# A change to a kernel

A Trainium2 kernel in Tile for eight cores. Each change is traced through the code before it is run; then its result is given, and at the end why.

## The inputs

From the reference program:

~~~python
kernel_name = 'mk_decoder_postln_d1_seqx_r4_af7456'
~~~

The reference program's inputs, by name, type and shape, before any split over the cores:

~~~text
x: bfloat16 [4, 512, 512]
ctx_1024: bfloat16 [4, 512, 256]
L0_attn_Wqkv_w: bfloat16 [4096, 512]
L0_attn_Wqkv_b: bfloat16 [4096]
L0_attn_lambda_q1: bfloat16 [128]
L0_attn_lambda_k1: bfloat16 [128]
L0_attn_lambda_q2: bfloat16 [128]
L0_attn_lambda_k2: bfloat16 [128]
L0_attn_subln_w: bfloat16 [256]
L0_attn_out_w: bfloat16 [512, 2048]
L0_attn_out_b: bfloat16 [512]
L0_xattn_in_proj_w: bfloat16 [512, 256]
L0_xattn_conv_w: bfloat16 [512, 1, 4]
L0_xattn_conv_b: bfloat16 [512]
L0_xattn_x_proj_w: bfloat16 [48, 512]
L0_xattn_dt_proj_w: bfloat16 [512, 16]
L0_xattn_dt_proj_b: bfloat16 [512]
L0_xattn_A_log: bfloat16 [512, 16]
L0_xattn_D: bfloat16 [512]
L0_ffn_sw1: bfloat16 [256, 512]
L0_ffn_swg: bfloat16 [256, 512]
L0_ffn_sw2: bfloat16 [512, 256]
L0_ffn_rw1: bfloat16 [16, 256, 128]
L0_ffn_rwg: bfloat16 [16, 256, 128]
L0_ffn_rw2: bfloat16 [16, 128, 256]
L0_ffn_Wg: bfloat16 [16, 512]
L0_ffn_Wdown: bfloat16 [128, 512]
L0_ffn_Wup: bfloat16 [512, 128]
L0_ffn_biases: bfloat16 [16]
~~~

## The kernel

This version passes the check below. Lines that stand in the diff are not repeated here, as marked.

~~~python
import math
import concourse.bass as bass
import concourse.tile as tile
# ... lines 4 to 11 stand in the diff
ET = mybir.EngineType
P = 128
LI = 0.8 - 0.6 * math.exp(-0.3)
EPS = 1e-5
SCALE = 128 ** -0.5
def input_shard_spec():
    b = ("core_a", "core_b")
    return {
        "x": (b, None, None),
        "ctx_1024": (b, None, None),
        "L0_attn_out_w": (None, "hbm"),
        "L0_xattn_dt_proj_w": ("hbm", None),
        "L0_xattn_dt_proj_b": ("hbm",),
        "L0_xattn_A_log": ("hbm", None),
        "L0_xattn_D": ("hbm",),
    }
def kernel(tc, ins, outs):
    nc = tc.nc
    out = outs[0]
    x, ctx = ins["x"], ins["ctx_1024"]
    Wqkv, bqkv = ins["L0_attn_Wqkv_w"], ins["L0_attn_Wqkv_b"]
    pid = nc.partition_id()
    hf = pid % 2
    oh = 1 - hf
    from contextlib import ExitStack
    st = ExitStack()
# ... lines 38 to 46 stand in the diff
        ipT = T([P, 2, 512], BF, "ipT")
        xpT = T([P, 4, 48], BF, "xpT")
        owT = T([P, 8, 512], BF, "owT")
        tr = nc.sync.dma_start_transpose
        ipw = ins["L0_xattn_in_proj_w"]
        xpw = ins["L0_xattn_x_proj_w"]
        tr(out=ctxT[:], in_=ctx[0])
        tr(out=ipT[:, :, 0:256], in_=ipw[bass.ds(hf * 256, 256), :])
        tr(out=ipT[:, :, 256:512], in_=ipw[bass.ds(oh * 256, 256), :])
        tr(out=xpT[:, 0:2, :], in_=xpw[:, bass.ds(hf * 256, 256)])
        tr(out=xpT[:, 2:4, :], in_=xpw[:, bass.ds(oh * 256, 256)])
        tr(out=xT[:], in_=x[0])
# ... lines 59 to 65 stand in the diff
        wgT = T([P, 4, 16], BF, "wgT")
        sw2T = T([P, 2, 512], BF, "sw2T")
        wuT = T([P, 1, 512], BF, "wuT")
# ... lines 69 to 83 stand in the diff
        ld(out=rows[0:8, :], in_=r2(bqkv[bass.ds(hf * 1024, 1024)]))
        ld(out=rows[8:12, :], in_=r2(bqkv[bass.ds(hf * 512 + 2048, 512)]))
        cb = ins["L0_xattn_conv_b"]
        ld(out=rows[12:14, :], in_=r2(cb[bass.ds(hf * 256, 256)]))
        ld(out=rows[14:16, :], in_=r2(cb[bass.ds(oh * 256, 256)]))
        ld(out=rows[16:18, :], in_=r2(ins["L0_xattn_dt_proj_b"][:]))
        ld(out=rows[18:20, :], in_=r2(ins["L0_xattn_D"][:]))
        ld(out=rows[20:22, :], in_=r2(ins["L0_attn_subln_w"][:]))
        cwt = T([P, 4, 4], BF, "cwt")
        cw = ins["L0_xattn_conv_w"].rearrange("d o k -> d (o k)")
        ld(out=cwt[:, 0:2, :], in_=cw[bass.ds(hf * 256, 256), :].rearrange("(t p) k -> p t k", p=P))
        ld(out=cwt[:, 2:4, :], in_=cw[bass.ds(oh * 256, 256), :].rearrange("(t p) k -> p t k", p=P))
        alog = T([P, 2, 16], BF, "alog")
        ld(out=alog[:], in_=ins["L0_xattn_A_log"].rearrange("(t p) n -> p t n", p=P))
        dtw = T([P, 2, 16], BF, "dtw")
        ld(out=dtw[:], in_=ins["L0_xattn_dt_proj_w"].rearrange("(t p) n -> p t n", p=P))
        bv = T([1, 512], BF, "bv")
        ld(out=bv[:], in_=bqkv[bass.ds(hf * 512 + 3072, 512)].unsqueeze(0))
# ... lines 102 to 138 stand in the diff
        pc = PM([P, 22], BF)
        nc.tensor.transpose(pc[:], rows[:], ident[0:22, 0:22])
        nc.vector.tensor_copy(cols[:], pc[:])
        dtwT = T([16, 2, P], BF, "dtwT")
        for t in range(2):
            pc = PM([16, P], BF)
            nc.tensor.transpose(pc[:], dtw[:, t, :], ident[:])
            nc.vector.tensor_copy(dtwT[:, t, :], pc[:])
        diagD = T([P, 2, P], BF, "diagD")
        for t in range(2):
# ... lines 149 to 162 stand in the diff
            nc.scalar.activation(u[:, t, :], pt[:], AF.Silu, bias=cols[:, 12 + t:13 + t])
        pt = PM([48, 512])
        for t in range(4):
            nc.tensor.matmul(pt[:], xpT[:, t, :], u[:, t, :], start=(t == 0), stop=(t == 3))
# ... lines 167 to 180 stand in the diff
            pt = PM()
            nc.tensor.matmul(pt[:], dtwT[:, t, :], xdbl[0:16, :], start=True, stop=True)
            nc.scalar.activation(dt_[:, t, :], pt[:], AF.Softplus, bias=cols[:, 16 + t:17 + t])
            nc.vector.tensor_tensor(du[:, t, :], dt_[:, t, :], u[:, t, :], op=ALU.mult)
        An = T([P, 2, 16], F32, "An")
        nc.scalar.activation(An[:], alog[:], AF.Exp)
        nc.vector.tensor_scalar(An[:], An[:], -1.0, None, op0=ALU.mult)
        lp = T([P, 2, P], F32, "lp")
        for k in range(2):
            nc.vector.tensor_tensor(lp[:, k, :], lamv[:, 2 * k, :], lamv[:, 2 * k + 1, :], op=ALU.mult)
        ls = T([P, 2], F32, "ls")
        nc.vector.reduce_sum(ls[:], lp[:], axis=AX.X)
        le = T([P, 2], F32, "le")
        nc.scalar.activation(le[:], ls[:], AF.Exp)
        lam = T([P, 2], F32, "lam")
# ... lines 196 to 209 stand in the diff
        for i in range(4):
            pt = PM()
            for c in range(4):
                nc.tensor.matmul(pt[:], xT[:, c, i * P:(i + 1) * P], wq[:, c, 1536:2048], start=(c == 0), stop=False)
# ... lines 214 to 223 stand in the diff
                n = 4 * g + k
# ... lines 225 to 265 stand in the diff
            W = (i + 1) * P
            mx = wk.tile([P, 8], BF, name="mx")
            for m in range(8):
                kk = 8 + (m // 4) * 2 + m % 2
                sp = ps.tile([P, 512], F32, name="sp")
                nc.tensor.matmul(sp[:, 0:W], qk[:, m, i * P:(i + 1) * P], qk[:, kk, 0:W], start=True, stop=False)
                nc.tensor.matmul(sp[:, i * P:W], ident[:], cmask[:], start=False, stop=True)
                nc.vector.reduce_max(mx[:, m:m + 1], sp[:, 0:W], axis=AX.X)
            pc = PM([8, P], BF)
            nc.tensor.transpose(pc[:], mx[:], ident[:])
            mT = wk.tile([8, P], BF, name="mT")
            nc.vector.tensor_copy(mT[:], pc[:])
            return mT
        def attn_fin(i, ost, ssq):
# ... lines 280 to 289 stand in the diff
                    nc.tensor.matmul(pt[:, hh, :], ost[:, hh, eb * P:(eb + 1) * P], dg[:, hh, :], start=True, stop=True)
                nc.vector.tensor_scalar(oT[:, eb], pt[:], subl[:, eb:eb + 1], None, op0=ALU.mult)
# ... lines 292 to 302 stand in the diff
                me = logical_to_physical_core_id(arm.logical)
                pe = logical_to_physical_core_id(arm.logical - r + (r ^ 1))
                pa = PhysicalAddress.from_phys(pe)
                cc.remote_dma(dst(r % 2), src(r % 2), remote_sem=sem, pid=pa.pnc, routing_id=pa.rid, dma_engine_mask=get_dma_mask_from_physical(me, pe))
        def send_tile(i):
            pair_send(lambda h: recvP[:, i, :], lambda h: psb[:, i, :], cc.sems[i])
            cc.wait_inc(cc.sems[i], 16, acquire=[recvP[:, i, :]])
        def send_y():
# ... lines 311 to 330 stand in the diff
            mv = wp.tile([P, 2], F32, name=nm + "mv")
            nc.vector.bn_aggr(mv[:], bs[:])
            rs = wp.tile([P, 1], F32, name=nm + "rs")
# ... lines 334 to 365 stand in the diff
        mvo = p2.tile([P, 2, 2], F32, name="mvo")
        rso = p2.tile([P, 2], F32, name="rso")
        nc.vector.tensor_copy(mvo[:], mvs[:, bass.ds(hf * 2, 2), :])
# ... lines 369 to 395 stand in the diff
                nc.tensor.matmul(pt[:, 0:16], x2T[:, c, s * P:(s + 1) * P], wgT[:, c, :], start=(c == 0), stop=(c == 3))
            pr = w2.tile([P, 16], F32, name="pr")
            nc.scalar.activation(pr[:], pt[:, 0:16], AF.Exp, scale=-1.0)
            nc.vector.tensor_scalar(pr[:], pr[:], 1.0, None, op0=ALU.add)
            nc.vector.reciprocal(pr[:], pr[:])
            sl = w2.tile([P, 16], F32, name="sl")
            nc.vector.tensor_tensor(sl[:], pr[:], gbias[:], op=ALU.add)
            m8 = w2.tile([P, 8], F32, name="m8")
            nc.vector.max(m8[:], sl[:])
            rp = w2.tile([P, 16], F32, name="rp")
            nc.vector.match_replace(out=rp[:], in_to_replace=m8[:], in_values=sl[:], imm_value=-1e30)
            nc.vector.tensor_tensor(rp[:], rp[:], sl[:], op=ALU.not_equal)
            nc.vector.tensor_tensor(pr[:], pr[:], rp[:], op=ALU.mult)
# ... lines 409 to 423 stand in the diff
            u_ = w2.tile([P, 2, 256], BF, name="u_", bufs=3)
            e = nc.gpsimd if k % 2 else nc.vector
            e.tensor_tensor(u_[:].rearrange("p a b -> p (a b)"), t_[:], r_[:], op=ALU.mult)
            return u_
        gp = pA.tile([P, 512], F32, name="gp", tag="g")
        hp = pA.tile([P, 512], F32, name="hp", tag="h")
        for blk in range(2):
            for c in range(4):
                nc.tensor.matmul(gp[:, blk * 256:(blk + 1) * 256], swgT[:, c, blk * P:(blk + 1) * P], x2T[:, c, :], start=(c == 0), stop=(c == 3))
            for c in range(4):
                nc.tensor.matmul(hp[:, blk * 256:(blk + 1) * 256], sw1T[:, c, blk * P:(blk + 1) * P], x2T[:, c, :], start=(c == 0), stop=(c == 3))
        u_ = glu(gp[:], hp[:], 0)
        for s in range(2):
            for blk in range(2):
                nc.tensor.matmul(pout[:, s, :], u_[:, blk, s * P:(s + 1) * P], sw2T[:, blk, :], start=(blk == 0), stop=False)
        for e in range(16):
            if e % 2 == 0:
# ... lines 441 to 447 stand in the diff
            for blk in range(2):
                sl_ = slice(e * 256 + blk * P, e * 256 + (blk + 1) * P)
                nc.tensor.matmul(gp[:, blk * 256:(blk + 1) * 256], rwgT[:, 0, sl_], xlT[:], start=True, stop=True)
                nc.tensor.matmul(hp[:, blk * 256:(blk + 1) * 256], rw1T[:, 0, sl_], xw[:, e % 2, :], start=True, stop=True)
            u_ = glu(gp[:], hp[:], e)
            for blk in range(2):
                nc.tensor.matmul(accT[:], rw2T[:, blk, e * P:(e + 1) * P], u_[:, blk, :], start=(e == 0 and blk == 0), stop=(e == 15 and blk == 1))
        aT = p2.tile([P, 256], BF, name="aT")
        nc.scalar.activation(aT[:], accT[:], AF.Copy)
        fin = p2.tile([P, 2, 512], F32, name="fin")
        res = p2.tile([P, 2, 512], BF, name="res")
        for s in range(2):
            nc.tensor.matmul(pout[:, s, :], aT[:, s * P:(s + 1) * P], wuT[:, 0, :], start=False, stop=True)
# ... lines 461 to 470 stand in the diff
~~~

## The check

Each version is built for the chip and then run in the instruction-level simulator with its race detector on. The run must end, and the outputs must be finite and agree with the reference within bounds. A version can fail by a data race, a semaphore race, a deadlock, NaN or inf, wrong values, a read of memory that it has not written, or a refusal by the build. The simulator fills memory that was never written with NaN and refuses most reads of bytes that still belong to an earlier tile. Tile gives a tile its slot at its first write; tiles of one tag take their slots in the order in which the code first writes them, while other ready work may be reordered; a deadlock over slots is found when the kernel is built.

## Change 1, to the kernel above

~~~diff
--- before.py
+++ after.py
@@ -4,8 +4,7 @@
 from concourse import mybir
 from concourse.libnrt import get_dma_mask_from_physical, logical_to_physical_core_id, PhysicalAddress
 from concourse.masks import make_identity, make_causal_mask
-from concourse.kernels.custom_comms.mesh import tile_mesh_allgather_device
-F32, BF = mybir.dt.float32, mybir.dt.bfloat16
+F32, BF, FH = mybir.dt.float32, mybir.dt.bfloat16, mybir.dt.float16
 AF = mybir.ActivationFunctionType
 ALU = mybir.AluOpType
 AX = mybir.AxisListType
@@ -38,9 +37,12 @@
     st2 = ExitStack()
     with st:
         cp = st.enter_context(tc.sbuf_pool(name="cp", bufs=1))
+        ph1 = ExitStack()
         dp = st.enter_context(tc.tile_pool(name="dp", bufs=1, space=bass.MemoryType.DRAM))
+        c1 = ph1.enter_context(tc.sbuf_pool(name="c1", bufs=1))
+        C1 = {"xT", "wq", "ctxT", "ipT", "xpT", "Bb", "Cb", "qk", "vt", "dt_", "du", "u", "lp", "lamv", "bv", "rows"}
         def T(shape, dt, name):
-            return cp.tile(shape, dt, name=name)
+            return (c1 if name in C1 else cp).tile(shape, dt, name=name, tag=name)
         xT = T([P, 4, 512], BF, "xT")
         wq = T([P, 4, 2048], BF, "wq")
         ctxT = T([P, 2, 512], BF, "ctxT")
@@ -59,7 +61,6 @@
         tr(out=wq[:, :, 0:1024], in_=Wqkv[bass.ds(hf * 1024, 1024), :])
         tr(out=wq[:, :, 1024:1536], in_=Wqkv[bass.ds(hf * 512 + 2048, 512), :])
         tr(out=wq[:, :, 1536:2048], in_=Wqkv[bass.ds(hf * 512 + 3072, 512), :])
-        tr(out=owT[:], in_=ins["L0_attn_out_w"][:, :])
         swgT = T([P, 4, 256], BF, "swgT")
         sw1T = T([P, 4, 256], BF, "sw1T")
         wdT = T([P, 4, 128], BF, "wdT")
@@ -69,15 +70,17 @@
         rwgT = T([P, 1, 4096], BF, "rwgT")
         rw1T = T([P, 1, 4096], BF, "rw1T")
         rw2T = T([P, 2, 2048], BF, "rw2T")
-        tr(out=swgT[:], in_=ins["L0_ffn_swg"][:, :])
-        tr(out=sw1T[:], in_=ins["L0_ffn_sw1"][:, :])
-        tr(out=wdT[:], in_=ins["L0_ffn_Wdown"][:, :])
-        tr(out=wgT[:], in_=ins["L0_ffn_Wg"][:, :])
-        tr(out=rwgT[:], in_=ins["L0_ffn_rwg"].rearrange("e h l -> (e h) l"))
-        tr(out=rw1T[:], in_=ins["L0_ffn_rw1"].rearrange("e h l -> (e h) l"))
-        tr(out=rw2T[:], in_=ins["L0_ffn_rw2"].rearrange("e l h -> (e l) h"))
-        tr(out=sw2T[:], in_=ins["L0_ffn_sw2"][:, :])
-        tr(out=wuT[:], in_=ins["L0_ffn_Wup"][:, :])
+        def late_loads():
+            tr(out=owT[:], in_=ins["L0_attn_out_w"][:, :])
+            tr(out=swgT[:], in_=ins["L0_ffn_swg"][:, :])
+            tr(out=sw1T[:], in_=ins["L0_ffn_sw1"][:, :])
+            tr(out=wdT[:], in_=ins["L0_ffn_Wdown"][:, :])
+            tr(out=wgT[:], in_=ins["L0_ffn_Wg"][:, :])
+            tr(out=rwgT[:], in_=ins["L0_ffn_rwg"].rearrange("e h l -> (e h) l"))
+            tr(out=rw1T[:], in_=ins["L0_ffn_rw1"].rearrange("e h l -> (e h) l"))
+            tr(out=rw2T[:], in_=ins["L0_ffn_rw2"].rearrange("e l h -> (e l) h"))
+            tr(out=sw2T[:], in_=ins["L0_ffn_sw2"][:, :])
+            tr(out=wuT[:], in_=ins["L0_ffn_Wup"][:, :])
         ld = nc.scalar.dma_start
         rows = T([22, P], BF, "rows")
         r2 = lambda ap: ap.rearrange("(a b) -> a b", b=P)
@@ -102,37 +105,37 @@
         lamv = T([P, 4, P], BF, "lamv")
         for k, nm in enumerate(("lambda_q1", "lambda_k1", "lambda_q2", "lambda_k2")):
             ld(out=lamv[:, k, :], in_=ins["L0_attn_" + nm][:].partition_broadcast(P))
-        outb = T([P, 512], BF, "outb")
-        ld(out=outb[:], in_=ins["L0_attn_out_b"][:].partition_broadcast(P))
+        outb = T([1, 512], BF, "outb")
+        ld(out=outb[:], in_=ins["L0_attn_out_b"][:].unsqueeze(0))
         gbias = T([P, 16], BF, "gbias")
         ld(out=gbias[:], in_=ins["L0_ffn_biases"][:].partition_broadcast(P))
-        xr = T([P, 4, 512], BF, "xr")
+        xr = c1.tile([P, 4, 512], BF, name="xr")
         ld(out=xr[:], in_=x[0].rearrange("(s p) d -> p s d", p=P))
+        nc.vector.tensor_scalar(outb[:], outb[:], 0.5, None, op0=ALU.mult)
         ident = T([P, P], BF, "ident")
         make_identity(nc, ident[:])
+        identh = T([P, P], FH, "identh")
+        nc.vector.tensor_copy(identh[:], ident[:])
         cmask = T([P, P], BF, "cmask")
         make_causal_mask(nc, cmask[:], mask_val=-1e30)
         epsc = T([P, 1], F32, "epsc")
         nc.vector.memset(epsc[:], EPS)
         onesr = T([1, P], BF, "onesr")
         nc.vector.memset(onesr[:], 1.0)
-        zr = T([1, 512], BF, "zr")
-        nc.vector.memset(zr[:], 0.0)
         sel16 = T([16, 16, P], BF, "sel16")
         nc.vector.tensor_copy(sel16[:], ident[0:16, 0:16].unsqueeze(2).to_broadcast([16, 16, P]))
         nsel = T([8, 8, P], BF, "nsel")
         nc.vector.tensor_scalar(nsel[:], sel16[0:8, 0:8, :], -1.0, None, op0=ALU.mult)
-        dgc = T([P, 4, 4, P], BF, "dgc")
+        pm = ph1.enter_context(tc.psum_pool(name="pm", bufs=2))
+        ps = ph1.enter_context(tc.psum_pool(name="ps", bufs=2))
+        po_ = ph1.enter_context(tc.psum_pool(name="po", bufs=3))
+        py = ph1.enter_context(tc.psum_pool(name="py", bufs=1))
+        wk = ph1.enter_context(tc.sbuf_pool(name="wk", bufs=2))
+        mb = ph1.enter_context(tc.sbuf_pool(name="mb", bufs=2))
+        dgc = mb.tile([P, 4, 4, P], BF, name="dgc", tag="dA")
         for t in range(4):
             for k in range(4):
                 nc.gpsimd.tensor_scalar(dgc[:, t, k, :], ident[:], cwt[:, t, k:k + 1], None, op0=ALU.mult)
-        ph1 = ExitStack()
-        pm = ph1.enter_context(tc.psum_pool(name="pm", bufs=2))
-        ps = ph1.enter_context(tc.psum_pool(name="ps", bufs=2))
-        po_ = ph1.enter_context(tc.psum_pool(name="po", bufs=1))
-        py = ph1.enter_context(tc.psum_pool(name="py", bufs=1))
-        wk = ph1.enter_context(tc.sbuf_pool(name="wk", bufs=2))
-        mb = ph1.enter_context(tc.sbuf_pool(name="mb", bufs=2))
         def PM(shape=(P, 512), dt=F32):
             return pm.tile(list(shape), dt, name="pmt", tag="pmt")
         cols = T([P, 22], F32, "cols")
@@ -149,14 +152,14 @@
             nc.vector.tensor_scalar(diagD[:, t, :], ident[:], cols[:, 18 + t:19 + t], None, op0=ALU.mult)
         subl = T([P, 2], F32, "subl")
         nc.vector.tensor_scalar(subl[:], cols[:, 20:22], 1.0 - LI, None, op0=ALU.mult)
-        xin = T([P, 4, 515], BF, "xin")
+        xin = mb.tile([P, 4, 515], FH, name="xin", tag="dA")
         nc.vector.memset(xin[:, :, 0:3], 0.0)
-        u = T([P, 4, 512], BF, "u")
+        u = T([P, 4, 512], FH, "u")
         for t in range(4):
             pt = PM()
             for c in range(2):
                 nc.tensor.matmul(pt[:], ipT[:, c, t * P:(t + 1) * P], ctxT[:, c, :], start=(c == 0), stop=(c == 1))
-            nc.vector.tensor_copy(xin[:, t, 3:515], pt[:])
+            nc.scalar.activation(xin[:, t, 3:515], pt[:], AF.Copy)
             pt = PM()
             for k in range(4):
                 nc.tensor.matmul(pt[:], dgc[:, t, k, :], xin[:, t, k:k + 512], start=(k == 0), stop=(k == 3))
@@ -167,14 +170,13 @@
         xdbl = T([48, 512], BF, "xdbl")
         nc.vector.tensor_copy(xdbl[:], pt[:])
         bcd = dp.tile([32, 512], BF, name="bcd")
-        nc.scalar.dma_start(out=bcd[:], in_=xdbl[16:48, :])
-        BC = []
-        for g in range(4):
-            bt = mb.tile([P, 4, 512], BF, name="Bt", bufs=3)
-            ct = mb.tile([P, 4, 512], BF, name="Ct", bufs=2)
-            nc.gpsimd.dma_start(out=bt[:], in_=bcd[4 * g:4 * g + 4, :].partition_broadcast(P))
-            nc.gpsimd.dma_start(out=ct[:], in_=bcd[16 + 4 * g:20 + 4 * g, :].partition_broadcast(P))
-            BC.append((bt, ct))
+        nc.sync.dma_start(out=bcd[:], in_=xdbl[16:48, :])
+        Bb = T([P, 16, 512], BF, "Bb")
+        Cb = T([P, 16, 512], BF, "Cb")
+        for lo, hi in ((0, 2), (2, 4), (4, 8), (8, 12), (12, 16)):
+            nc.sync.dma_start(out=Bb[:, lo:hi, :], in_=bcd[lo:hi, :].partition_broadcast(P))
+            nc.sync.dma_start(out=Cb[:, lo:hi, :], in_=bcd[16 + lo:16 + hi, :].partition_broadcast(P))
+        late_loads()
         dt_ = T([P, 2, 512], F32, "dt_")
         du = T([P, 2, 512], BF, "du")
         for t in range(2):
@@ -196,14 +198,14 @@
         nc.vector.memset(lam[:, 0:1], 1.0)
         nc.vector.tensor_tensor(lam[:, 1:2], le[:, 1:2], le[:, 0:1], op=ALU.subtract)
         nc.vector.tensor_scalar(lam[:, 1:2], lam[:, 1:2], -LI, None, op0=ALU.add)
-        qk = T([P, 12, 512], BF, "qk")
-        vt = T([P, 4, 2, 260], BF, "vt")
+        qk = T([P, 12, 512], FH, "qk")
+        vt = T([P, 4, 2, 260], FH, "vt")
         nc.gpsimd.memset(vt[:, :, :, 256:257], 1.0)
         for m in range(12):
             pt = PM()
             for c in range(4):
                 nc.tensor.matmul(pt[:], wq[:, c, m * P:(m + 1) * P], xT[:, c, :], start=(c == 0), stop=(c == 3))
-            if m % 2:
+            if m % 3 != 2:
                 nc.scalar.activation(qk[:, m, :], pt[:], AF.Identity, bias=cols[:, m:m + 1])
             else:
                 nc.vector.tensor_scalar(qk[:, m, :], pt[:], cols[:, m:m + 1], None, op0=ALU.add)
@@ -214,10 +216,10 @@
             nc.tensor.matmul(pt[:], onesr[:], bv[:], start=False, stop=True)
             nc.scalar.activation(vt[:, i, :, 0:256], pt[:].rearrange("p (g e) -> p g e", g=2), AF.Identity)
         yps = {}
-        ysb = T([P, 2, 2, 256], BF, "ysb")
+        ysb = T([P, 2, 2, 256], FH, "ysb")
         def mamba_chunk(t, g):
             if g == 0:
-                yps[t] = py.tile([P, 512], F32, name="yps%d" % t)
+                yps[t] = py.tile([P, 512], F32, name="yps")
                 nc.tensor.matmul(yps[t][:], diagD[:, t, :], u[:, t, :], start=True, stop=False)
             dA = mb.tile([P, 4, 512], F32, name="dA")
             for k in range(4):
@@ -225,41 +227,42 @@
                 nc.scalar.activation(dA[:, k, :], dt_[:, t, :], AF.Exp, scale=An[:, t, n:n + 1])
             nc.gpsimd.memset(dA[:, :, 0:1], 0.0)
             dB = mb.tile([P, 4, 512], BF, name="dB")
-            nc.gpsimd.tensor_tensor(dB[:], BC[g][0][:], du[:, t, :].unsqueeze(1).to_broadcast([P, 4, 512]), op=ALU.mult)
-            h = mb.tile([P, 4, 512], BF, name="h")
+            nc.gpsimd.tensor_tensor(dB[:], Bb[:, 4 * g:4 * g + 4, :], du[:, t, :].unsqueeze(1).to_broadcast([P, 4, 512]), op=ALU.mult)
+            h = mb.tile([P, 4, 512], BF, name="h", bufs=3)
             nc.vector.tensor_tensor_scan(h[:].rearrange("p a b -> p (a b)"), dA[:].rearrange("p a b -> p (a b)"), dB[:].rearrange("p a b -> p (a b)"), 0.0, op0=ALU.mult, op1=ALU.add)
-            hC = mb.tile([P, 4, 512], BF, name="hC")
+            hC = h
             e = nc.gpsimd if g % 2 else nc.vector
-            e.tensor_tensor(hC[:], h[:], BC[g][1][:], op=ALU.mult)
+            e.tensor_tensor(hC[:], h[:], Cb[:, 4 * g:4 * g + 4, :], op=ALU.mult)
             for k in range(4):
                 nc.tensor.matmul(yps[t][:], ident[:], hC[:, k, :], start=False, stop=(g == 3 and k == 3))
             if g == 3:
                 nc.vector.tensor_copy(ysb[:, :, t, :], yps[t][:].rearrange("p (h l) -> p h l", h=2))
-        psb = T([P, 4, 512], BF, "psb")
+        psb = T([P, 4, 512], FH, "psb")
         def attn_head(i, hh, ost, ssq, mT):
             g = hh // 2
             W = (i + 1) * P
-            po = po_.tile([P, 2, 512], F32, name="po")
+            pj = []
             for j in range(2):
                 m = hh * 2 + j
                 kk = 8 + g * 2 + j
                 sp = ps.tile([P, 512], F32, name="sp")
+                nc.tensor.matmul(sp[:, 0:W].rearrange("p (a b) -> p a b", b=P), nsel[:, m, :], mT[:].unsqueeze(1).to_broadcast([8, i + 1, P]), start=True, stop=False)
                 for jj in range(i + 1):
-                    o_ = sp[:, jj * P:(jj + 1) * P]
-                    nc.tensor.matmul(o_, qk[:, kk, jj * P:(jj + 1) * P], qk[:, m, i * P:(i + 1) * P], start=True, stop=False)
-                    if jj == i:
-                        nc.tensor.matmul(o_, cmask[:], ident[:], start=False, stop=False)
-                    nc.tensor.matmul(o_, nsel[:, m, :], mT[:], start=False, stop=True)
-                pT = wk.tile([P, 512], BF, name="pT", bufs=3)
+                    nc.tensor.matmul(sp[:, jj * P:(jj + 1) * P], qk[:, kk, jj * P:(jj + 1) * P], qk[:, m, i * P:(i + 1) * P], start=False, stop=False)
+                nc.tensor.matmul(sp[:, i * P:W], cmask[:], ident[:], start=False, stop=True)
+                pT = wk.tile([P, 512], FH, name="pT", bufs=3)
                 nc.scalar.activation(pT[:, 0:W], sp[:, 0:W], AF.Exp, scale=SCALE)
+                po = po_.tile([P, 512], F32, name="po")
+                pj.append(po)
                 for jj in range(i + 1):
-                    nc.tensor.matmul(po[:, j, 0:257], pT[:, jj * P:(jj + 1) * P], vt[:, jj, g, 0:257], start=(jj == 0), stop=(jj == i))
+                    nc.tensor.matmul(po[:, 0:257], pT[:, jj * P:(jj + 1) * P], vt[:, jj, g, 0:257], start=(jj == 0), stop=(jj == i))
             rr = wk.tile([P, 2], F32, name="rr")
-            nc.vector.reciprocal(rr[:], po[:, :, 256])
+            for j in range(2):
+                nc.vector.reciprocal(rr[:, j:j + 1], pj[j][:, 256:257])
             nc.vector.tensor_tensor(rr[:], rr[:], lam[:], op=ALU.mult)
             t1 = wk.tile([P, 256], F32, name="t1")
-            nc.scalar.activation(t1[:], po[:, 0, 0:256], AF.Copy, scale=rr[:, 0:1])
-            nc.vector.scalar_tensor_tensor(ost[:, hh, :], po[:, 1, 0:256], rr[:, 1:2], t1[:], op0=ALU.mult, op1=ALU.add)
+            nc.scalar.activation(t1[:], pj[0][:, 0:256], AF.Copy, scale=rr[:, 0:1])
+            nc.vector.scalar_tensor_tensor(ost[:, hh, :], pj[1][:, 0:256], rr[:, 1:2], t1[:], op0=ALU.mult, op1=ALU.add)
             jk = wk.tile([P, 256], BF, name="jk")
             nc.scalar.activation(jk[:], ost[:, hh, :], AF.Square, accum_out=ssq[:, hh:hh + 1])
         def attn_max(i):
@@ -280,10 +283,10 @@
             rst = wk.tile([P, 4], F32, name="rst")
             nc.scalar.activation(rst[:], ssq[:], AF.Ln, scale=1.0 / 256, bias=epsc[:])
             nc.scalar.activation(rst[:], rst[:], AF.Exp, scale=-0.5)
-            dg = wk.tile([P, 4, P], BF, name="dg")
+            dg = wk.tile([P, 4, P], FH, name="dg")
             for hh in range(4):
                 nc.vector.tensor_scalar(dg[:, hh, :], ident[:], rst[:, hh:hh + 1], None, op0=ALU.mult)
-            oT = wk.tile([P, 2, 4, P], BF, name="oT")
+            oT = wk.tile([P, 2, 4, P], FH, name="oT")
             for eb in range(2):
                 pt = PM([P, 4, P])
                 for hh in range(4):
@@ -292,11 +295,13 @@
             pt = PM()
             for hh in range(4):
                 for eb in range(2):
-                    nc.tensor.matmul(pt[:], oT[:, eb, hh, :], owT[:, hh * 2 + eb, :], start=(hh + eb == 0), stop=(hh == 3 and eb == 1))
+                    nc.tensor.matmul(pt[:], oT[:, eb, hh, :], owT[:, hh * 2 + eb, :], start=(hh + eb == 0), stop=False)
+            nc.tensor.matmul(pt[:], onesr[:], outb[:], start=False, stop=True)
             nc.scalar.activation(psb[:, i, :], pt[:], AF.Copy)
-        recvP = T([P, 4, 512], BF, "recvP")
-        yfull = T([P, 4, 256], BF, "yfull")
-        cc = st2.enter_context(tc.collective(replica_groups=[list(range(8))], shared_outs=[recvP[:], yfull[:]], sems=5, alternate_barrier_sems=True))
+        recvP = T([P, 4, 512], FH, "recvP")
+        yfull = T([P, 4, 256], FH, "yfull")
+        gat = dp.tile([8, 2, P, 512], BF, name="gat")
+        cc = st2.enter_context(tc.collective(replica_groups=[list(range(8))], shared_outs=[recvP[:], yfull[:], gat[:]], sems=7, alternate_barrier_sems=True))
         def pair_send(dst, src, sem):
             for arm in tc.SwitchCoreId([ET.Pool], n=128):
                 r = arm.logical % 8
@@ -311,20 +316,6 @@
             pair_send(lambda h: yfull[:, 2 * h:2 * h + 2, :], lambda h: ysb[:, 1 - h], cc.sems[4])
             cc.wait_inc(cc.sems[4], 16, acquire=[yfull[:]])
             nc.vector.tensor_copy(yfull[:, bass.ds(hf * 2, 2), :], ysb[:, bass.ds(hf, 1), :, :].rearrange("p a t l -> p (a t) l"))
-        chunks = [(t, g) for g in range(4) for t in range(2)]
-        ci = 0
-        for i in (3, 1, 2, 0):
-            mamba_chunk(*chunks[ci]); ci += 1
-            mT = attn_max(i)
-            ost = wk.tile([P, 4, 256], BF, name="ost")
-            ssq = wk.tile([P, 4], F32, name="ssq")
-            for hh in range(4):
-                if hh == 2:
-                    mamba_chunk(*chunks[ci]); ci += 1
-                attn_head(i, hh, ost, ssq, mT)
-            attn_fin(i, ost, ssq)
-            send_tile(i)
-        send_y()
         def ln_stats(src, wp, nm):
             bs = wp.tile([P, 6], F32, name=nm + "bs")
             nc.vector.bn_stats(bs[:], src)
@@ -334,32 +325,54 @@
             nc.scalar.activation(rs[:], mv[:, 1:2], AF.Ln, bias=epsc[:])
             nc.scalar.activation(rs[:], rs[:], AF.Exp, scale=-0.5)
             return mv, rs
+        late = c1.tile([P, 4, 1024], F32, name="late", tag="wq")
+        pre, x1h, sg = late[:, :, 0:512], late[:, :, 512:768], late[:, :, 768:1024]
+        mvs = T([P, 4, 2], F32, "mvs")
+        rss = T([P, 4], F32, "rss")
+        def pre_tile(i):
+            nc.gpsimd.tensor_tensor(pre[:, i, :], xr[:, i, :], psb[:, i, :], op=ALU.add)
+        def ln1_tile(i):
+            nc.vector.tensor_tensor(pre[:, i, :], pre[:, i, :], recvP[:, i, :], op=ALU.add)
+            bs = wk.tile([P, 6], F32, name="l1bs")
+            nc.vector.bn_stats(bs[:], pre[:, i, :])
+            nc.vector.bn_aggr(mvs[:, i, :], bs[:])
+            nc.scalar.activation(rss[:, i:i + 1], mvs[:, i, 1:2], AF.Ln, bias=epsc[:])
+            nc.scalar.activation(rss[:, i:i + 1], rss[:, i:i + 1], AF.Exp, scale=-0.5)
+            nc.vector.tensor_scalar(x1h[:, i, :], pre[:, i, bass.ds(hf * 256, 256)], mvs[:, i, 0:1], rss[:, i:i + 1], op0=ALU.subtract, op1=ALU.mult)
+            nc.scalar.activation(sg[:, i, :], x1h[:, i, :], AF.Exp, scale=-1.0)
+            nc.vector.tensor_scalar(sg[:, i, :], sg[:, i, :], 1.0, None, op0=ALU.add)
+            nc.vector.reciprocal(sg[:, i, :], sg[:, i, :])
+            nc.gpsimd.tensor_tensor(sg[:, i, :], sg[:, i, :], x1h[:, i, :], op=ALU.mult)
+        chunks = [(t, g) for t in range(2) for g in range(4)]
+        ci = 0
+        order = (3, 1, 2, 0)
+        mts = {}
+        mts[3] = attn_max(3)
+        for oi, i in enumerate(order):
+            mamba_chunk(*chunks[ci]); ci += 1
+            mT = mts[i]
+            ost = wk.tile([P, 4, 256], FH, name="ost")
+            ssq = wk.tile([P, 4], F32, name="ssq")
+            for hh in range(4):
+                if hh == 2:
+                    if oi < 3:
+                        mts[order[oi + 1]] = attn_max(order[oi + 1])
+                    mamba_chunk(*chunks[ci]); ci += 1
+                    if oi > 0:
+                        ln1_tile(order[oi - 1])
+                attn_head(i, hh, ost, ssq, mT)
+            if oi == 3:
+                send_y()
+            attn_fin(i, ost, ssq)
+            pre_tile(i)
+            send_tile(i)
+        ln1_tile(order[3])
         ph1.close()
         p2 = st.enter_context(tc.sbuf_pool(name="p2", bufs=1))
         w2 = st.enter_context(tc.sbuf_pool(name="w2", bufs=2))
         pA = st.enter_context(tc.psum_pool(name="pA", bufs=2))
         pB = st.enter_context(tc.psum_pool(name="pB", bufs=1))
-        pre = p2.tile([P, 4, 512], F32, name="pre")
-        nc.vector.tensor_tensor(pre[:], xr[:], outb[:].unsqueeze(1).to_broadcast([P, 4, 512]), op=ALU.add)
-        own = p2.tile([P, 4, 512], BF, name="own")
-        mvs = p2.tile([P, 4, 2], F32, name="mvs")
-        rss = p2.tile([P, 4], F32, name="rss")
-        x1h = p2.tile([P, 4, 256], F32, name="x1h")
-        for i in (3, 1, 2, 0):
-            nc.vector.tensor_tensor(own[:, i, :], psb[:, i, :], recvP[:, i, :], op=ALU.add)
-            nc.vector.tensor_tensor(pre[:, i, :], pre[:, i, :], own[:, i, :], op=ALU.add)
-            bs = w2.tile([P, 6], F32, name="l1bs")
-            nc.vector.bn_stats(bs[:], pre[:, i, :])
-            nc.vector.bn_aggr(mvs[:, i, :], bs[:])
-            nc.scalar.activation(rss[:, i:i + 1], mvs[:, i, 1:2], AF.Ln, bias=epsc[:])
-            nc.scalar.activation(rss[:, i:i + 1], rss[:, i:i + 1], AF.Exp, scale=-0.5)
-            nc.vector.tensor_scalar(x1h[:, i, :], pre[:, i, bass.ds(hf * 256, 256)], mvs[:, i, 0:1], rss[:, i:i + 1], op0=ALU.subtract, op1=ALU.mult)
-        sg = p2.tile([P, 4, 256], F32, name="sg")
-        nc.scalar.activation(sg[:], x1h[:], AF.Exp, scale=-1.0)
-        nc.vector.tensor_scalar(sg[:], sg[:], 1.0, None, op0=ALU.add)
-        nc.vector.reciprocal(sg[:], sg[:])
-        nc.vector.tensor_tensor(sg[:], sg[:], x1h[:], op=ALU.mult)
-        gg = p2.tile([P, 4, 256], BF, name="gg")
+        gg = p2.tile([P, 4, 256], FH, name="gg")
         nc.vector.tensor_tensor(gg[:], sg[:], yfull[:], op=ALU.mult)
         x1o = p2.tile([P, 2, 512], F32, name="x1o")
         yf = p2.tile([P, 2, 512], F32, name="yf")
@@ -369,27 +382,27 @@
         nc.vector.tensor_copy(rso[:], rss[:, bass.ds(hf * 2, 2)])
         for s in range(2):
             nc.vector.tensor_scalar(x1o[:, s, :], pre[:, bass.ds(hf * 2 + s, 1), :].rearrange("p a b -> p (a b)"), mvo[:, s, 0:1], rso[:, s:s + 1], op0=ALU.subtract, op1=ALU.mult)
-            pt = pA.tile([P, 4, P], BF, name="tp", tag="g")
-            for c in range(4):
-                nc.tensor.transpose(pt[:, c, :], gg[:, c, s * P:(s + 1) * P], ident[:])
+            pt = pA.tile([P, 4, P], FH, name="tp", tag="g")
+            for c in range(4):
+                nc.tensor.transpose(pt[:, c, :], gg[:, c, s * P:(s + 1) * P], identh[:])
             nc.vector.tensor_tensor(yf[:, s, :], pt[:].rearrange("p a b -> p (a b)"), x1o[:, s, :], op=ALU.add)
         x2 = p2.tile([P, 2, 512], F32, name="x2")
-        x2b = p2.tile([P, 2, 512], BF, name="x2b")
-        x2T = p2.tile([P, 4, 256], BF, name="x2T")
+        x2b = p2.tile([P, 2, 512], FH, name="x2b")
+        x2T = p2.tile([P, 4, 256], FH, name="x2T")
         for s in range(2):
             mv, rs = ln_stats(yf[:, s, :], w2, "l2")
             nc.vector.tensor_scalar(x2[:, s, :], yf[:, s, :], mv[:, 0:1], rs[:], op0=ALU.subtract, op1=ALU.mult)
             nc.scalar.activation(x2b[:, s, :], x2[:, s, :], AF.Copy)
-            pt = pA.tile([P, 4, P], BF, name="tp", tag="g")
-            for c in range(4):
-                nc.tensor.transpose(pt[:, c, :], x2b[:, s, c * P:(c + 1) * P], ident[:])
+            pt = pA.tile([P, 4, P], FH, name="tp", tag="g")
+            for c in range(4):
+                nc.tensor.transpose(pt[:, c, :], x2b[:, s, c * P:(c + 1) * P], identh[:])
             nc.vector.tensor_copy(x2T[:, :, s * P:(s + 1) * P], pt[:])
-        xlT = p2.tile([P, 256], BF, name="xlT")
+        xlT = p2.tile([P, 256], FH, name="xlT")
         pt = pA.tile([P, 512], F32, name="pxl", tag="g")
         for c in range(4):
             nc.tensor.matmul(pt[:, 0:256], wdT[:, c, :], x2T[:, c, :], start=(c == 0), stop=(c == 3))
         nc.scalar.activation(xlT[:], pt[:, 0:256], AF.Copy)
-        wT = p2.tile([16, 256], BF, name="wT")
+        wT = p2.tile([16, 256], FH, name="wT")
         for s in range(2):
             pt = pB.tile([P, 512], F32, name="pg", tag="bc")
             for c in range(4):
@@ -409,15 +422,15 @@
             sm_ = w2.tile([P, 1], F32, name="sm_")
             nc.vector.reduce_sum(sm_[:], pr[:], axis=AX.X)
             nc.vector.reciprocal(sm_[:], sm_[:])
-            wb = w2.tile([P, 16], BF, name="wb")
+            wb = w2.tile([P, 16], FH, name="wb")
             nc.vector.tensor_scalar(wb[:], pr[:], sm_[:], 2.5, op0=ALU.mult, op1=ALU.mult)
-            pw = pB.tile([16, P], BF, name="pw", tag="bc")
-            nc.tensor.transpose(pw[:], wb[:], ident[:])
+            pw = pB.tile([16, P], FH, name="pw", tag="bc")
+            nc.tensor.transpose(pw[:], wb[:], identh[:])
             nc.vector.tensor_copy(wT[:, s * P:(s + 1) * P], pw[:])
         pout = pB.tile([P, 2, 512], F32, name="pout")
         accT = pB.tile([P, 256], F32, name="accT")
         def glu(gp, hp, k):
-            r_ = w2.tile([P, 512], BF, name="r_", bufs=3)
+            r_ = w2.tile([P, 512], FH, name="r_", bufs=3)
             nc.scalar.activation(r_[:], gp, AF.Relu)
             t_ = w2.tile([P, 512], BF, name="t_", bufs=3)
             nc.vector.tensor_tensor(t_[:], hp, r_[:], op=ALU.mult)
@@ -441,7 +454,7 @@
                 bc = pB.tile([P, 2, 256], F32, name="bc", tag="bc")
                 for k in range(2):
                     nc.tensor.matmul(bc[:, k, :], sel16[:, e + k, :], wT[:], start=True, stop=True)
-                xw = w2.tile([P, 2, 256], BF, name="xw")
+                xw = w2.tile([P, 2, 256], FH, name="xw")
                 nc.vector.tensor_tensor(xw[:], bc[:], xlT[:].unsqueeze(1).to_broadcast([P, 2, 256]), op=ALU.mult)
             gp = pA.tile([P, 512], F32, name="gp", tag="g")
             hp = pA.tile([P, 512], F32, name="hp", tag="h")
@@ -461,10 +474,21 @@
             nc.vector.tensor_tensor(fin[:, s, :], pout[:, s, :], x2[:, s, :], op=ALU.add)
             mv, rs = ln_stats(fin[:, s, :], w2, "l3")
             nc.vector.tensor_scalar(res[:, s, :], fin[:, s, :], mv[:, 0:1], rs[:], op0=ALU.subtract, op1=ALU.mult)
+            for arm in tc.SwitchCoreId([ET.Pool], n=128):
+                r = arm.logical % 8
+                if r:
+                    me = logical_to_physical_core_id(arm.logical)
+                    pe = logical_to_physical_core_id(arm.logical - r)
+                    pa = PhysicalAddress.from_phys(pe)
+                    cc.remote_dma(gat[r, s], res[:, s, :], remote_sem=cc.sems[5 + s], pid=pa.pnc, routing_id=pa.rid, dma_engine_mask=get_dma_mask_from_physical(me, pe))
+        of = out.rearrange("b t d -> (b t) d")
+        for arm in tc.SwitchCoreId([ET.Pool, ET.SP, ET.Activation], n=128):
+            r = arm.logical % 8
+            if r == 0:
+                me = logical_to_physical_core_id(arm.logical)
+                tot = sum(bin(get_dma_mask_from_physical(logical_to_physical_core_id(arm.logical + k), me)).count("1") for k in range(1, 8))
+                for s in range(2):
+                    nc.sync.dma_start(out=of[s * P:(s + 1) * P, :], in_=res[:, s, :])
+                    cc.wait_inc(cc.sems[5 + s], tot, acquire=[gat[:, s]])
+                    nc.scalar.dma_start(out=of[256:, :].rearrange("(r s p) d -> s r p d", s=2, p=P)[s], in_=gat[1:, s])
         st2.close()
-        every = p2.tile([P, 8, 1024], BF, name="every")
-        tile_mesh_allgather_device(tc, every[:], res[:].rearrange("p a b -> p (a b)"), "R p f -> S p R f", replica_groups=[list(range(8))])
-        of = out.rearrange("b t d -> (b t) d")
-        for r in range(8):
-            eng = nc.sync if r % 2 else nc.scalar
-            eng.dma_start(out=of[r * 256:(r + 1) * 256, :].rearrange("(s p) d -> p s d", p=P), in_=every[:, r, :].rearrange("p (s d) -> p s d", s=2))
~~~

### Trace

1. The diff in order:
 - Pools: `c1` opens under `ph1`, and the names in `C1` move into it. `FH` is added.
 - `owT` and the FFN weights load in `late_loads`.
 - `outb` becomes one row, halved. `xr` moves to `c1`, and `identh` appears.
 - `dgc` and `xin` share tag `dA` in `mb`. PSUM pools become pm 2, ps 2, po 3, py 1.
 - `Bb`/`Cb` replace the per-group tiles.
 - `qk`, `vt`, `psb`, `ysb`, `recvP`, `yfull` become fp16.
 - `hC = h`, with three `h` slots.
 - `attn_head` seeds its scores by a broadcast `nsel` matmul.
 - `gat` in DRAM, `sems=7`.
 - `late` takes tag `wq`. The LN1 work moves into the loop.
 - Phase 2 uses fp16 tiles. The output gathers onto core 0.

2. PSUM banks. `pm` 2, `ps` 2, `po` 3 of one bank each, `py` 1 with `yps` shared by both `t`: 8 of 8. Chunks now run (0,0)..(0,3), (1,0)..(1,3). Chunk (0,3) copies `yps` into `ysb` before (1,0) writes the next `yps`, so one slot suffices. A head takes two `po` tiles and the next takes the third plus a freed one; each is released after `scalar_tensor_tensor`. No cycle.

3. Accumulation in `attn_head`. For i=3, W=512: the `nsel` matmul with `start=True` covers columns 0:512, four key matmuls add with `start=False`, and `cmask` adds to 384:512. For i=0, W=128, the same on one block. By the Trainium skill's PSUM page, the first matmul clears the bank's bits and sets those of its columns, so later ones add. The moving operand repeats `mT` in a free dimension only, which is legal. `stop` on a subrange changes no bits.

4. Tag `dA`. `dgc` is 4096 bytes, `xin` 4 x 515 x 2 = 4120, `dA` 8192, two slots. `dgc` is written first, `xin` second; the first `dA` takes `dgc`'s slot after the four conv groups, the second takes `xin`'s. All conv reads precede in the code. Closed.

5. Bias. Each core of a pair adds `onesr` x 0.5 `outb` into its partial. The sum `psb + recvP` carries it once. The halving in bf16 is exact. `pre_tile` adds `xr` and `psb`, `ln1_tile` adds `recvP`: the old sum in another order.

6. Pair exchange. For order 3,1,2,0, `ln1_tile(3)` is traced in the trip for 1, after `send_tile(3)` with its `acquire=[recvP[:, i, :]]`. `send_y` comes in the last trip after `mamba_chunk` (1,3), which fills `ysb`. Both partners do the same order, so a Pool wait meets an increment issued earlier by the peer. Seven semaphores: 0..3 tiles, 4 y, 5 and 6 the gather.

7. Gather. `gat[r, s]` is [128, 512], as is `res[:, s, :]`. `tot` sums the popcounts of the seven senders' masks to core 0, which are the masks they pass. The read `gat[1:, s]` is [7,128,512], and the view of `of[256:, :]` for index s has the same shape. Only core 0 writes `out`. Which cores' outputs are compared is not printed, so nothing is concluded there.

8. Space in phase 1, bytes per partition:
 - `c1`: 4096 `xT`, 16384 `wq`, 2048 `ctxT`, 2048 `ipT`, 384 `xpT`, 32768 `Bb`+`Cb`, 12288 `qk`, 4160 `vt`, 4096 `dt_`, 2048 `du`, 4096 `u`, 3072 `lp`+`lamv`+`bv`, 256 `rows`, 4096 `xr` = 91840.
 - `cp`: about 64108.
 - `mb`: 16384 + 8192 + 12288 = 36864.
 - `wk`: 2 x 6992 + 3072 = 17056.
 - Sum 209868, with about 300 of padding to 32 bytes. The Trainium skill's SBUF page gives about 208 KiB, 212992. It fits with some 2.8 KB spare.

9. `late`. `c1.tile([P, 4, 1024], F32, name="late", tag="wq")` is 16384 bytes, exactly `wq`'s slot. The first write is in `pre_tile(3)`, after every `qk` and `vt` matmul has read `wq`. Inside the loop each slice is written before it is read: `pre` by `pre_tile`, `x1h` and `sg` in `ln1_tile`.

10. Who reads `late` last? After `ln1_tile(order[3])` the code runs `ph1.close()`, and `c1` was entered in `ph1`. After that come `nc.vector.tensor_tensor(gg[:], sg[:], yfull[:], op=ALU.mult)` and `nc.vector.tensor_scalar(x1o[:, s, :], pre[:, bass.ds(hf * 2 + s, 1), :]...`. Both `sg` and `pre` are views of `late`, whose pool is closed. `mvs` and `rss`, read just as late, go through `T` into `cp`, since their names are not in `C1`. So `late` is the one tile that outlives its pool.

11. Can `p2` avoid those bytes? The spare of about 2.8 KB cannot hold `p2`: `x1o`, `yf`, `x2`, `fin` are 4096 each, `gg`, `x2b`, `x2T`, `res` 2048 each, above 24 KB in all, plus `w2`. It must reuse what `ph1` freed. `c1` is the lowest of `ph1`'s SBUF pools, and `wq` its second tile, at offsets 4096 to 20480. A `p2` laid from the start of the freed region covers that slot.

12. Consequence. A tile's release depends on all its accessors, the `gg` and `x1o` instructions included. `gg` needs a slot in `p2`. If `p2` needs the region of `c1` back, `p2` waits for the release of `late`, which waits for the instruction that writes `gg`, which waits for `p2`. That is a cycle. Were the region handed over at the close instead, `gg` or `x1o` could land over `sg` or `pre` still unread, a foreign read. Only placement clear of `late` would escape both.

13. fp16 elsewhere. `tp` is FH with FH input and `identh`, so the transposes keep the input dtype. Bf16 weights with fp16 moving operands are both 2-byte; the Trainium skill does not say they may not mix. `hC = h` writes in place over identical indices.

14. Forecast: the likeliest failure is the slot cycle between `late` and `p2` after `ph1.close()`, found while building; a foreign read is second. The arithmetic, PSUM and semaphores are expected to hold.

Verdict before the run: it deadlocks (chance of passing: 33 in 100).

### Result

The version deadlocked.

~~~text
concourse.bass_interp.DeadlockException: Deadlock detected!
Core 0, ins I-2057, BassTilePoolBoundary (release boundary of pool c1) from kernel.py::370 deadlocked waiting for instruction I-2085, InstTensorScalarPtr from kernel.py::384 to complete in instruction I-2057
Core 0, ins I-2057, BassTilePoolBoundary (release boundary of pool c1) from kernel.py::370 deadlocked waiting for instruction I-2071, InstTensorTensor from kernel.py::376 to complete in instruction I-2057
Core 0, ins I-2057, BassTilePoolBoundary (release boundary of pool c1) from kernel.py::370 deadlocked waiting for instruction I-2078, InstTensorScalarPtr from kernel.py::384 to complete in instruction I-2057
Core 0, ins I-2058, BassTilePoolBoundary (alloc boundary of pool p2) from kernel.py::371 deadlocked waiting for instruction I-2057, BassTilePoolBoundary (release boundary of pool c1) from kernel.py::370 to complete in instruction I-2058
Core 0, ins I-2061, BassTilePoolBoundary (alloc boundary of pool w2) from kernel.py::372 deadlocked waiting for instruction I-2057, BassTilePoolBoundary (release boundary of pool c1) from kernel.py::370 to complete in instruction I-2061
Core 0, ins I-2071, InstTensorTensor from kernel.py::376 deadlocked waiting for instruction I-2058, BassTilePoolBoundary (alloc boundary of pool p2) from kernel.py::371 to complete in instruction I-2071
Core 0, ins I-2076, InstTensorCopy from kernel.py::381 deadlocked waiting for instruction I-2058, BassTilePoolBoundary (alloc boundary of pool p2) from kernel.py::371 to complete in instruction I-2076
Core 0, ins I-2077, InstTensorCopy from kernel.py::382 deadlocked waiting for instruction I-2058, BassTilePoolBoundary (alloc boundary of pool p2) from kernel.py::371 to complete in instruction I-2077
~~~

## Trying a fix

Steps 10 and 12 found it: I-2057 (`c1` release, line 370) waits for I-2071 (`gg`) and I-2078 and I-2085 (`x1o`), I-2071 waits for I-2058 (`p2` alloc), and I-2058 for I-2057. `late`, hence its tag `wq`, belongs in `cp`, which outlives `ph1`.

~~~diff
--- before.py
+++ after.py
@@ -41,5 +41,5 @@
         dp = st.enter_context(tc.tile_pool(name="dp", bufs=1, space=bass.MemoryType.DRAM))
         c1 = ph1.enter_context(tc.sbuf_pool(name="c1", bufs=1))
-        C1 = {"xT", "wq", "ctxT", "ipT", "xpT", "Bb", "Cb", "qk", "vt", "dt_", "du", "u", "lp", "lamv", "bv", "rows"}
+        C1 = {"xT", "ctxT", "ipT", "xpT", "Bb", "Cb", "qk", "vt", "dt_", "du", "u", "lp", "lamv", "bv", "rows"}
         def T(shape, dt, name):
             return (c1 if name in C1 else cp).tile(shape, dt, name=name, tag=name)
@@ -326,5 +326,5 @@
             nc.scalar.activation(rs[:], rs[:], AF.Exp, scale=-0.5)
             return mv, rs
-        late = c1.tile([P, 4, 1024], F32, name="late", tag="wq")
+        late = cp.tile([P, 4, 1024], F32, name="late", tag="wq")
         pre, x1h, sg = late[:, :, 0:512], late[:, :, 512:768], late[:, :, 768:1024]
         mvs = T([P, 4, 2], F32, "mvs")
~~~

No instruction after `ph1.close()` touches a `c1` tile any more, so its release no longer waits for `gg` or `x1o`. Phase 1 keeps its total, as 16384 bytes move from `c1` to `cp`; phase 2 has about 80 KB in `cp` and ample room for `p2` and `w2`. The deadlock may have hidden a fault in the gather on core 0, where `tot`, `gat` and the single writer of `out` are untried; that risk keeps the chance moderate. Chance of passing: 62 in 100.

The patched version passed the check.

The run confirms that with `late` and `wq` in `cp` the cycle is gone, and that no second fault stopped this version in the check; it was not run on a chip. The patch cures the fault. It gives up the release of 16384 bytes at `ph1.close()`. A separate pool for `wq` and `late`, kept open in phase 2, is another place to mend. No run tested either hunk alone.

## Why change 1 failed

What decides the case is a rule that the message shows: the release of a pool waits for every accessor of its tiles, views included, and a pool that is opened on the freed space by default waits for that release. In the passing kernel before the change, `pre`, `sg` and `x1h` were `p2` tiles, so nothing after `ph1.close()` read a tile of a pool that had been closed.

On a chip. The build stops while the instructions are being ordered, so no program exists and nothing reaches a chip.

The trace in hindsight. The forecast was right, and steps 10 and 12 decided it. Step 10's "the one tile that outlives its pool" holds: `xr` and the other `c1` tiles have their last reads before the close.

Recounted, the items of `c1` in step 8 do sum to 91840 and the whole to 209868; the `cp` and padding figures were given without terms. The spare of about 2.8 KB is far below `p2`'s 24 KB, so step 11's conclusion that `p2` must reuse freed space stands. Its offsets for `wq`, 4096 to 20480, follow the order of the `tile()` calls, although `ctxT`, `ipT` and `xpT` are written before `xT` and `wq`; nothing printed supports them, and the message needs none, since `p2` waits for the release of `c1` as a whole.

Step 6 is wrong to speak of a Pool wait: by default `cc.wait_inc` executes nothing and holds no engine, and this core's later accesses to the buffer in `acquire=` wait for the count. That does not bear on this deadlock.

Step 12 left two alternatives open, a foreign read and a placement clear of `late`; the result settles it as a cycle. Its last sentence asks too little: a place clear of `late` but still in the space of `c1` would not help, since the boundary of `p2` waits for the release of the whole pool.

Step 2 is loose on `po`: the first tile of a head has its last read in the `activation` that writes `t1`, and only the second is read by `scalar_tensor_tensor`. That bears on nothing here. The failing run did not test the fp16 and gather steps; the patched version keeps both parts and passes, with core 0 as the one writer of `out`.

To carry over. When a change moves a tile into a pool that closes between phases, follow every view of that tile past the close: an access there that must wait for a pool laid on the freed space makes the release and the allocation wait on each other.
